# A change to a kernel

A Trainium2 kernel in raw Bass. Each change is traced through the code before it is run; then its result is given, and at the end why.

## The inputs

From the reference program:

~~~python
kernel_name = 'mk_adj_preln_d4_adj_r2_c4ac04'
~~~

The reference program's inputs, by name, type and shape:

~~~text
x: float32 [64, 128, 256]
adj: int32 [128, 128]
L0_gnn_Wq: float32 [256, 256]
L0_gnn_bq: float32 [256]
L0_gnn_Wk: float32 [256, 256]
L0_gnn_bk: float32 [256]
L0_gnn_Wv: float32 [256, 256]
L0_gnn_bv: float32 [256]
L0_gnn_Wo: float32 [256, 256]
L0_gnn_bo: float32 [256]
L1_gnn_W: float32 [256, 512]
L1_gnn_b: float32 [256]
L2_gnn_W_heads: float32 [4, 256, 256]
L2_gnn_a_heads: float32 [4, 512]
L2_gnn_W_out: float32 [1024, 256]
L2_gnn_a_out: float32 [512]
L2_gnn_w1: float32 [256, 256]
L2_gnn_b1: float32 [256]
L2_gnn_w2: float32 [256, 256]
L2_gnn_b2: float32 [256]
L2_gnn_ln_gamma: float32 [256]
L2_gnn_ln_beta: float32 [256]
L3_gnn_W: float32 [256, 128]
L3_gnn_a: float32 [2, 128, 1]
~~~

## The kernel

This version passes the check below. Parts that the changes do not touch are left out, as marked.

~~~python
import numpy as np
import concourse.bass as bass
from concourse import mybir
from contextlib import ExitStack
FP32 = mybir.dt.float32
BF16 = mybir.dt.bfloat16
F32R = mybir.dt.float32r
INT32 = mybir.dt.int32
ALU = mybir.AluOpType
ACT = mybir.ActivationFunctionType
AX = mybir.AxisListType
N = 128
D = 256
KC = D // N
G = 2
H0, DH = 8, 32
# ... lines 17 to 26 left out
    def group(self, lag):
        g = self.t - lag
        there = not isinstance(g, int) or 0 <= g < self.groups
        return there, g, (self.phase - lag) % 2
# ... lines 31 to 41 left out
def positive(n):
    return not isinstance(n, int) or n > 0
def build_program(nc, x, adj, L0_gnn_Wq, L0_gnn_bq, L0_gnn_Wk, L0_gnn_bk, L0_gnn_Wv, L0_gnn_bv, L0_gnn_Wo,
# ... lines 45 to 53 left out
    with ctx:
        def sb(name, shape, dt=FP32):
            return ctx.enter_context(nc.sbuf_tensor(name, shape, dt))
        def sem(name):
            return ctx.enter_context(nc.semaphore(name))
        x_all = sb("x_all", [N, B, D])
        wh_f = sb("wh_f", [N, KC, DH])
# ... lines 61 to 64 left out
        ident = consts[:, 0:N]
# ... lines 66 to 68 left out
        ident_bf = sb("ident_bf", [N, N], BF16)
# ... lines 70 to 73 left out
        hide0 = sb("hide0", [N, 4, N], BF16)
# ... lines 75 to 80 left out
        bq_c = sb("bq_c", [N, KC])
# ... lines 82 to 101 left out
        probs = sb("probs", [N, 4, 4, N])
        probsT = sb("probsT", [N, 4, 4, N])
        negtop0 = sb("negtop0", [N, 4, 4])
        sum0 = sb("sum0", [N, 2, 4, 4])
        rsum0 = sb("rsum0", [N, 4, 4])
        rwide0 = sb("rwide0", [N, 4, 4 * DH])
# ... lines 108 to 132 left out
        with ExitStack() as early:
# ... lines 134 to 139 left out
            with ExitStack() as layer0:
                sb_0 = taker(layer0)
                wqT_hi, wqT_lo, wkT_hi, wkT_lo, wvT_hi, wvT_lo = [
# ... lines 143 to 145 left out
                hT_hi = sb_0("hT_hi", [N, KC, G, N], F32R)
                hT_lo = sb_0("hT_lo", [N, KC, G, N], F32R)
                qT = sb_0("qT", [N, KC, G, N])
                kT = sb_0("kT", [N, KC, G, N])
                v1 = sb_0("v1", [N, 2, G, H0, DH])
# ... lines 151 to 167 left out
        bank = [ctx.enter_context(nc.psum_tensor(f"bank{i}", [N, 512], FP32)) for i in range(8)]
        raw = probsT[:, :, :, :].rearrange("p a b n -> p (a b n)").rearrange("p (w c d) -> p w c d", w=4, c=2)
# ... lines 170 to 182 left out
        class Pre:
            def __init__(self, k):
# ... lines 185 to 187 left out
                self.bias = sem(f"bias{k}")
                self.x = sem(f"x_done{k}")
        pre = [Pre(k) for k in range(4)]
        def pre_dve(dve, k, at):
            there, g, p = at.group(-2)
            if not there:
                return
            s = pre[k]
            if k == 0:
                dve.wait_ge(x_loaded[p], (g - p) * 8 + 16)
            for c in range(G):
                last = nc.vector.bn_stats(st[:, p, c, :], x_all[:, bass.ds(g * G + c, 1), :].rearrange("p a d -> p (a d)"))
            last.then_inc(s.stats, 1)
        def stats_written(dve, k, at):
            there, g, p = at.group(-2)
            if there:
                dve.wait_ge(pre[k].stats, g * 2 + 1)
        def moments_dve(k, at):
            there, g, p = at.group(-2)
            if not there:
                return
            s = pre[k]
            for c in range(G):
                last = nc.vector.bn_aggr(mv[:, p, c, :], st[:, p, c, :])
            last.then_inc(s.stats, 1)
        def pre_pool(pool, k, at):
# ... lines 214 to 220 left out
            nc.gpsimd.tensor_tensor(var_eps[:, p, :], mv[:, p, :, 1], eps_tile[:, :], ALU.add).then_inc(s.norm, 1)
# ... lines 222 to 224 left out
            nc.gpsimd.tensor_tensor(mean_rstd[:, p, :], mv[:, p, :, 0], rstd[:, p, :], ALU.mult).then_inc(s.norm, 1)
            pool.wait_ge(s.norm, g * 4 + 3)
            nc.gpsimd.tensor_tensor(shift[:, p, :], mean_rstd[:, p, :], minus_one[:, :], ALU.mult).then_inc(s.norm, 1)
        def pre_act(act, k, at, lag=-1):
            there, g, p = at.group(lag)
            if not there:
                return
            s = pre[k]
            act.wait_ge(s.norm, g * 4 + 4)
            for c in range(G):
                last = nc.scalar.activation(h[:, p, c, :], x_all[:, bass.ds(g * G + c, 1), :].rearrange("p a d -> p (a d)"),
                                            ACT.Relu, bias=shift[:, p, c:c + 1], scale=rstd[:, p, c:c + 1])
            last.then_inc(s.h, 1)
        def x_group(g):
            return x_all[:, bass.ds(g * G, G), :]
        def bias_pool(pool, k, at, row):
            there, g, p = at.group(0)
            if not there:
                return
            pool.wait_ge(pre[k].h, g + 1)
            nc.gpsimd.tensor_tensor(x_group(g), x_group(g), row[:, :, :].broadcast_to([N, G, D]), ALU.add).then_inc(pre[k].bias, 1)
        hT0_hi = sem("hT0_hi")
        hT0_lo = sem("hT0_lo")
        hT0_full = sem("hT0_full")
        q_full = sem("q_full")
        k_full = sem("k_full")
        v_full = sem("v_full")
        q_ready = sem("q_ready")
# ... lines 253 to 258 stand in the diff
        pT0_act = sem("pT0_act")
        pT0_dve = sem("pT0_dve")
        av_full = sem("av_full")
        rsum0_step = sem("rsum0_step")
        rT_full = sem("rT_full")
        rT_ready = sem("rT_ready")
        aT_ready = sem("aT_ready")
        o_full = sem("o_full")
        hd_ready = sem("hd_ready")
        hdT_full = sem("hdT_full")
        w1_lo = sem("w1_lo")
        hdT_ready = [sem("hdT_hi_ready"), sem("hdT_lo_ready")]
        ahT_full = sem("ahT_full")
        ahT_ready = [sem("ahT_hi_ready"), sem("ahT_lo_ready")]
        o1_full = sem("o1_full")
        hT2_full = sem("hT2_full")
# ... lines 275 to 284 left out
        w_hi = sem("w_hi")
        w_lo = sem("w_lo")
# ... lines 287 to 333 left out
        def load(dst, src):
            FIRST_LOADS.append((dst, src))
# ... lines 336 to 339 left out
        for dst, src in ((bq_c, L0_gnn_bq), (bk_c, L0_gnn_bk), (bv_c, L0_gnn_bv), (b1_c, L2_gnn_b1)):
            load(dst[:, :], src)
        load(bo_row[:, 0, :], L0_gnn_bo.partition_broadcast(N))
        def load(dst, src):
            LATER_LOADS.append((dst, src))
        load(raw1[:, :, :], L1_gnn_W.rearrange("(c p) e -> p c e", p=N))
        for dst, src in ((degb_row, L1_gnn_b), (b2_row, L2_gnn_b2),
                         (gamma_row, L2_gnn_ln_gamma), (beta_row, L2_gnn_ln_beta)):
            load(dst[:, 0, :], src.partition_broadcast(N))
# ... lines 349 to 362 left out
        def _(sp):
            for dst, src in FIRST_LOADS:
                sp.dma_start(dst, src).then_inc(loads_done, 16)
            for g in range(2):
                sp.dma_start(x_group(g), x_d[:, g * G:(g + 1) * G, :]).then_inc(x_loaded[g], 16)
            for dst, src in LATER_LOADS:
                sp.dma_start(dst, src).then_inc(later_loads_done, 16)
# ... lines 370 to 378 left out
        def _(pool):
# ... lines 380 to 397 left out
            if PHASES > 2:
                pool.wait_ge(pre[1].x, NG)
                def step2(at):
                    there, g, p = at.group(4)
                    if there:
                        pool.wait_ge(y_step, g * 3 + 3)
                        nc.gpsimd.tensor_tensor(var_y[:, :], mv_y[:, :, 1], eps_tile[:, :], ALU.add).then_inc(y_norm, 1)
# ... lines 405 to 408 left out
                    if there:
                        pool.wait_ge(yn_ready, g + 1)
                        nc.gpsimd.tensor_tensor(y[:, :], y[:, :], gamma_row[:, :, :].broadcast_to([N, G, D]),
                                                ALU.mult).then_inc(yg_ready, 1)
                        pool.wait_ge(yg_ready, g + 1)
                        nc.gpsimd.tensor_tensor(x_group(g), x_group(g), y[:, :], ALU.add).then_inc(pre[2].x, 1)
                run_steps(pool, NG, step2, deepest=4)
            if PHASES > 3:
                pool.wait_ge(pre[2].x, NG)
                run_steps(pool, NG, lambda at: pre_pool(pool, 3, at), 4)
        @block.vector
        def _(dve):
            count = [0]
            def link(ins):
                count[0] += 1
                ins.then_inc(dve_setup, 1)
# ... lines 425 to 430 stand in the diff
                nc.vector.tensor_scalar(hide0[:, i, :], adj_f[:, :], 0.0, HIDE, ALU.is_equal, ALU.mult)
            link(nc.vector.tensor_scalar(edge[:, :], adj_f[:, :], 0.0, 0.0, ALU.not_equal, ALU.add, accum_out=edges[:, :]))
            link(nc.vector.reciprocal(poison[:, :], edges[:, :]))
            link(nc.vector.tensor_scalar(poison[:, :], poison[:, :], 0.0, None, ALU.mult))
            assert count[0] == MASKS_DONE
            for c in range(KC):
                link(nc.vector.tensor_scalar(bv_wide[:, c, :], ones[:, :], bv_c[:, c:c + 1], None, ALU.mult))
            assert count[0] == BV_DONE
            for i, dst in ((1, wkT_hi), (3, woT)):
                dve.wait_ge(weights_T, i + 1)
                nc.vector.tensor_copy(dst[:, :, :], bank[i][:, :].rearrange("p (c o) -> p c o", c=2)).then_inc(weights_dve, 1)
            dve.wait_ge(weights_act, 2)
            dve.wait_ge(weights_dve, 1)
            for i, lo, hi in ((0, wqT_lo, wqT_hi), (1, wkT_lo, wkT_hi), (2, wvT_lo, wvT_hi)):
                nc.vector.tensor_tensor(lo[:, :, :], bank[i][:, :].rearrange("p (c o) -> p c o", c=2), hi[:, :, :].bitcast(FP32),
# ... lines 446 to 451 left out
            link(nc.vector.tensor_tensor(bo_row[:, 0, :], bank[7][:, 0:D], bo_row[:, 0, :], ALU.add))
# ... lines 453 to 462 left out
            def late_part(i):
                if i == 0:
                    dve.wait_ge(later_loads_done, LATER_LOADED)
                    for k in range(4):
                        nc.vector.tensor_scalar(hide2[:, k, :], adj_f[:, :], 0.0, HIDE, ALU.is_le, ALU.mult)
                    late(nc.vector.reduce_sum(deg[:, :], adj_f[:, :], AX.X))
                    late(nc.vector.tensor_scalar(degb_row[:, 0, :], degb_row[:, 0, :], deg[:, :], None, ALU.mult))
                    late(nc.vector.tensor_scalar(neg3[:, :], adj_f[:, :], -1.0, 1.0, ALU.mult, ALU.add))
                    late(nc.vector.tensor_scalar(neg3[:, :], neg3[:, :], NEG, None, ALU.mult))
                if i in (1, 2):
                    s = i - 1
                    for hh in range(H2):
                        late(nc.vector.tensor_tensor(prod4, wh[:, :, hh, :], av[:, hh, s:s + 1, :].broadcast_to([N, KC, D]), ALU.mult))
                        late(nc.vector.reduce_sum(wh_f[:, :, s * H2 + hh], prod4, AX.X))
                if i in (0, 3):
                    s = i // 3
                    for k in (slice(0, H2), slice(H2, H2 * KC)):
                        late(nc.vector.tensor_tensor(prod8, wout[:, k, 0:D], a_out_rows[:, s:s + 1, :].broadcast_to([N, H2, D]), ALU.mult))
                        late(nc.vector.reduce_sum(wout[:, k, D + s], prod8, AX.X))
                if i == 3:
                    for s in range(2):
                        late(nc.vector.tensor_tensor(prod3, w3[:, :, 0:F3], a3_rows[:, s:s + 1, :].broadcast_to([N, KC, F3]), ALU.mult))
                        late(nc.vector.reduce_sum(w3[:, :, F3 + s], prod3, AX.X))
            def step0(at):
                f, g, p = at.group(0)
                b, gb, pb = at.group(1)
                z, gz, _ = at.group(2)
                def probs_T(r):
# ... lines 491 to 497 stand in the diff
                    nc.vector.tensor_tensor(x_group(gz), bank[2][:, :].rearrange("p (c d) -> p c d", c=G), x_group(gz),
                                            ALU.add).then_inc(pre[0].x, 1)
                if f:
                    dve.wait_ge(k_full, g + 1)
                    if positive(g):
                        dve.wait_ge(s0_full, g * 4)
                    for c in range(KC):
                        last = nc.vector.tensor_scalar(kT[:, c], bank[0][:, c * 256:(c + 1) * 256].rearrange("p (c n) -> p c n", c=G),
                                                       bk_c[:, c:c + 1], None, ALU.add)
# ... lines 507 to 554 stand in the diff
            assert late_count[0] == LATE_DONE
            def step1(at):
                pre_dve(dve, 1, at)
                f, g, p = at.group(0)
                b, gb, pb = at.group(1)
                stats_written(dve, 1, at)
                if f:
                    for ready, hi, lo, b0 in ((hdT_ready, hdT_hi, hdT_lo, 0), (ahT_ready, ahT_hi, ahT_lo, 2)):
                        dve.wait_ge(ready[0], g + 1)
                        nc.vector.tensor_tensor(lo[:, p], bank[b0 + p][:, :].rearrange("p (k c n) -> p k c n", k=KC, c=G),
                                                hi[:, p].bitcast(FP32), ALU.subtract).then_inc(ready[1], 1)
                moments_dve(1, at)
                n, gn, pn = at.group(-1)
                if n:
                    dve.wait_ge(pre[1].h, gn + 1)
                    if positive(gn - 1):
                        dve.wait_ge(hdT_full, gn - 1)
                    nc.vector.tensor_scalar(hd[:, pn], h[:, pn], deg[:, :], None, ALU.mult).then_inc(hd_ready, 1)
                if b:
                    dve.wait_ge(o1_full, gb + 1)
                    dve.wait_ge(pre[1].bias, gb + 1)
                    nc.vector.tensor_tensor(x_group(gb), bank[4 + pb][:, :].rearrange("p (c d) -> p c d", c=G), x_group(gb),
                                            ALU.add).then_inc(pre[1].x, 1)
# ... lines 578 to 584 left out
            def step2(at):
# ... lines 586 to 590 left out
                def elu_head(i):
                    dve.wait_ge(hd2_exp, gm * 4 + i + 1)
                    nc.vector.tensor_scalar(em[:, i % 2], em[:, i % 2], 1.0, -1.0, ALU.min, ALU.add).then_inc(hd2_elu, 1)
# ... lines 594 to 605 left out
                def soft(c):
                    dve.wait_ge(scores2, g * 2 + c + 1)
                    nc.vector.scalar_tensor_tensor(probs[:, c], probs[:, c], LEAK2, probs[:, c], ALU.mult, ALU.max).then_inc(soft2, 1)
                    dve.wait_ge(soft2, g * 4 + c * 2 + 1)
                    nc.vector.tensor_reduce(negtop2[:, c, :], probs[:, c], AX.X, ALU.max, negate=True).then_inc(soft2, 1)
                def normalise(c):
# ... lines 612 to 614 left out
                    nc.vector.tensor_tensor(probs[:, c], probs[:, c], rsum2[:, c, :].unsqueeze(2).broadcast_to([N, H2, N]),
                                            ALU.mult).then_inc(soft2n, 1)
# ... lines 617 to 621 left out
                if f:
# ... lines 623 to 625 left out
                    nc.vector.tensor_scalar(left[:, :], bank[0][0:64, 0:N], left_mul[0:64], left_add[0:64], ALU.mult, ALU.add)
                    nc.vector.tensor_scalar(right_rows[:, :], bank[0][0:64, 0:N], right_mul[0:64], right_add[0:64],
                                            ALU.mult, ALU.add).then_inc(lr_step, 1)
                    dve.wait_ge(lr_step, g * 2 + 1)
                    nc.vector.tensor_tensor(right[:, :, :], right_rows[:, :].unsqueeze(1).broadcast_to([64, H2, N]),
                                            head_rows[0:64], ALU.mult).then_inc(lr_step, 1)
# ... lines 632 to 635 left out
                if e:
# ... lines 637 to 639 left out
                    nc.vector.tensor_tensor(y[:, :], bank[7][:, :].rearrange("p (c d) -> p c d", c=G),
                                            b2_row[:, :, :].broadcast_to([N, G, D]), ALU.add).then_inc(y_step, 1)
# ... lines 642 to 662 left out
                if l:
                    dve.wait_ge(scores3, gl + 1)
                    nc.vector.scalar_tensor_tensor(t3[:, 0], t3[:, 0], LEAK2, t3[:, 0], ALU.mult, ALU.max).then_inc(top3, 1)
                    dve.wait_ge(top3, gl * 2 + 1)
                    nc.vector.tensor_reduce(negtop[:, :], t3[:, 0], AX.X, ALU.max, negate=True).then_inc(top3, 1)
                pre_dve(dve, 2, at)
                stats_written(dve, 2, at)
                if l:
# ... lines 671 to 673 left out
                    for c in range(G):
                        last = nc.vector.tensor_scalar(t3[:, 0, c, :], t3[:, 0, c, :], rsum3[:, c:c + 1], None, ALU.mult)
# ... lines 676 to 678 left out
                moments_dve(2, at)
# ... lines 680 to 683 left out
                if e:
                    dve.wait_ge(y_norm, ge * 2 + 2)
                    for c in range(G):
                        last = nc.vector.tensor_scalar(y[:, c, :], y[:, c, :], mv_y[:, c, 0:1], rstd_y[:, c:c + 1],
                                                       ALU.subtract, ALU.mult)
# ... lines 689 to 694 left out
                if l:
                    dve.wait_ge(at3_exp, gl + 1)
                    nc.vector.tensor_scalar(em3[:, :, :, :], em3[:, :, :, :], 1.0, -1.0, ALU.min, ALU.add).then_inc(at3_elu, 1)
# ... lines 698 to 702 left out
                if o2:
# ... lines 704 to 711 left out
                    for c in range(G):
                        last = nc.vector.tensor_scalar(diag[:, 0, c, :], ident, wh2[:, po, c, D + 1:D + 2], None, ALU.mult)
# ... lines 714 to 717 left out
                if isinstance(at.t, int) and at.t == 0:
                    for i, (lo, w, hi) in enumerate(((wh_lo, wh, wh_hi), (wout_lo, wout, wout_hi))):
                        dve.wait_ge(w_hi, i + 1)
                        nc.vector.tensor_tensor(flat(lo), flat(w), flat(hi).bitcast(FP32), ALU.subtract).then_inc(w_lo, 1)
# ... lines 722 to 724 left out
            def step3(at):
                n, gn, _ = at.group(-1)
# ... lines 727 to 729 left out
                pre_dve(dve, 3, at)
# ... lines 731 to 735 left out
                if m:
                    xs = x_all[:, bass.ds(gm * G, G), F3:D]
                    nc.vector.tensor_tensor(xs, xs, h3[:, at.quarter(1), :, 0:F3], ALU.add)
                stats_written(dve, 3, at)
                if e:
                    dve.wait_ge(rsum4, ge + 1)
                    for c in range(G):
                        xs = x_all[:, bass.ds(ge * G + c, 1), 0:F3].rearrange("p a d -> p (a d)")
                        last = nc.vector.scalar_tensor_tensor(xs, bank[4][:, c * F3:(c + 1) * F3], rsum3[:, c:c + 1], xs, ALU.mult, ALU.add)
                    last.then_inc(pre[3].x, 1)
                moments_dve(3, at)
                if m:
                    dve.wait_ge(scores4, gm + 1)
                    nc.vector.scalar_tensor_tensor(t3[:, pm], t3[:, pm], LEAK3, t3[:, pm], ALU.mult, ALU.max).then_inc(soft4, 1)
                    dve.wait_ge(soft4, gm * 3 + 1)
                    nc.vector.tensor_tensor(t3[:, pm], t3[:, pm], neg3[:, :].unsqueeze(1).broadcast_to([N, G, N]), ALU.add).then_inc(soft4, 1)
                if f:
# ... lines 753 to 755 left out
                    for c in range(G):
                        last = nc.vector.tensor_scalar(diag[:, p, c, :], ident, h3[:, at.quarter(0), c, F3 + 1:F3 + 2], None, ALU.mult)
                    last.then_inc(diag3, 1)
                if m:
                    dve.wait_ge(soft4, gm * 3 + 2)
                    nc.vector.tensor_reduce(negtop[:, :], t3[:, pm], AX.X, ALU.max, negate=True).then_inc(soft4, 1)
                if n:
                    dve.wait_ge(hT3_full, gn + 1)
                    if positive(gn):
                        dve.wait_ge(w3_full, gn)
                    nc.vector.tensor_copy(hT[:, :, :, :], bank[0][:, :].rearrange("p (k c n) -> p k c n", k=KC, c=G)).then_inc(hT3, 1)
            if PHASES > 3:
                dve.wait_ge(pre[2].x, NG)
                run_steps(dve, NG, step3, 4)
        @block.scalar
        def _(act):
            def step0(at):
                f, g, p = at.group(0)
                b, gb, pb = at.group(1)
                def probs_T(r):
# ... lines 776 to 789 stand in the diff
                    act.wait_ge(q_full, g + 1)
                    if positive(g):
# ... lines 792 to 828 stand in the diff
                act.wait_ge(weights_T, i + 1)
                nc.scalar.copy(dst[:, :, :], bank[i][:, :].rearrange("p (c o) -> p c o", c=2)).then_inc(weights_act, 1)
            run_steps(act, NG, step0)
            def step1(at):
                f, g, p = at.group(0)
                if f:
                    act.wait_ge(hdT_full, g + 1)
                    if positive(g - 1):
                        act.wait_ge(o1_full, g - 1)
                    nc.scalar.copy(hdT_hi[:, p], bank[p][:, :].rearrange("p (k c n) -> p k c n", k=KC, c=G)).then_inc(hdT_ready[0], 1)
                    act.wait_ge(ahT_full, g + 1)
                    nc.scalar.copy(ahT_hi[:, p], bank[2 + p][:, :].rearrange("p (k c n) -> p k c n", k=KC, c=G)).then_inc(ahT_ready[0], 1)
                n, gn, _ = at.group(-1)
                if n and positive(gn - 1):
                    act.wait_ge(ahT_full, gn - 1)
                pre_act(act, 1, at)
            if PHASES > 1:
                act.wait_ge(pre[0].x, NG)
                act.wait_ge(weights_T, 6)
                nc.scalar.copy(adjT[:, :], bank[6][:, 0:N]).then_inc(weights_act, 1)
                for i in range(2):
                    act.wait_ge(weights_T, 7 + i)
                    nc.scalar.copy(w1T_hi[:, i * 2:i * 2 + 2, :], bank[4 + i][:, :].rearrange("p (c o) -> p c o", c=2)).then_inc(weights_act, 1)
                run_steps(act, NG, step1)
            def step2(at):
# ... lines 854 to 857 left out
                def high_agg(i):
# ... lines 859 to 862 left out
                    nc.scalar.copy(aggT_hi[:, dc, :, c, :], bank[3 + (2 + i) % 4][:, :].rearrange("p (h n) -> p h n", h=H2)).then_inc(agg_hi, 1)
                def exp_head(i):
# ... lines 865 to 867 left out
                    nc.scalar.activation(em[:, i % 2], bank[3 + i % 2][:, :].rearrange("p (k n) -> p k n", k=KC),
                                         ACT.Exp).then_inc(hd2_exp, 1)
                def high_head(i, gm):
# ... lines 871 to 873 left out
                    nc.scalar.copy(headsT_hi[:, i].rearrange("p k c n -> p k (c n)"), em[:, i % 2]).then_inc(hd2_hi, 1)
                def scores_out(c):
# ... lines 876 to 878 left out
                    nc.scalar.activation(probs[:, c], bank[1 + c][:, :].rearrange("p (h n) -> p h n", h=H2),
                                         ACT.Identity).then_inc(scores2, 1)
                def exp_scores(c):
                    act.wait_ge(soft2, g * 4 + c * 2 + 2)
                    for hh in range(H2):
                        last = nc.scalar.activation(probs[:, c, hh, :], probs[:, c, hh, :], ACT.Exp, bias=negtop2[:, c, hh:hh + 1],
                                                    accum_out=sum2[:, c, hh:hh + 1])
                    last.then_inc(exp2, 1)
                def probs_T(c):
                    act.wait_ge(pT2_full, gm * 2 + c + 1)
                    if positive(gm) and c == 0:
                        act.wait_ge(agg_full, gm * 4)
                    nc.scalar.copy(probsT[:, c], bank[3 + c][:, :].rearrange("p (h n) -> p h n", h=H2)).then_inc(pT2_ready, 1)
                if m:
                    probs_T(0)
                if o2:
                    high_head(3, go)
                if m:
                    probs_T(1)
                    if not positive(gm):
                        act.wait_ge(w_lo, 2)
# ... lines 900 to 909 left out
                if l:
# ... lines 911 to 915 left out
                    for c in range(G):
                        last = nc.scalar.activation(t3[:, 0, c, :], bank[7][:, c * N:(c + 1) * N], ACT.Identity,
                                                    bias=wh2[:, pl, c, D:D + 1])
# ... lines 919 to 921 left out
                if l:
                    act.wait_ge(top3, gl * 2 + 2)
                    for c in range(G):
                        last = nc.scalar.activation(t3[:, 0, c, :], t3[:, 0, c, :], ACT.Exp, bias=negtop[:, c:c + 1],
# ... lines 926 to 933 left out
                if l:
# ... lines 935 to 937 left out
                    nc.scalar.copy(p3T[:, :, :], bank[7][:, 0:G * N].rearrange("p (c n) -> p c n", c=G)).then_inc(pT3_ready, 1)
# ... lines 939 to 941 left out
                if l:
# ... lines 943 to 945 left out
                    nc.scalar.activation(em3[:, :, :, :], bank[7][:, :].rearrange("p (k c n) -> p k c n", k=KC, c=G),
                                         ACT.Exp).then_inc(at3_exp, 1)
                if o2:
# ... lines 949 to 951 left out
                    nc.scalar.copy(wh2[:, po, 0, :], bank[5][:, 0:D + 2]).then_inc(wh2_act, 1)
                n, gn, _ = at.group(-1)
                if n and positive(gn - 1):
                    act.wait_ge(agg_full, (gn - 1) * 4)
                pre_act(act, 2, at)
                if n and not positive(gn):
                    act.wait_ge(late_setup, LATE_DONE)
                    for hi, w in ((wh_hi, wh), (wout_hi, wout)):
                        nc.scalar.copy(flat(hi), flat(w)).then_inc(w_hi, 1)
# ... lines 961 to 963 left out
                if l:
# ... lines 965 to 967 left out
                    for c in range(KC):
                        last = nc.scalar.activation(uT[:, c], bank[7][:, c * 256:(c + 1) * 256].rearrange("p (c n) -> p c n", c=G),
                                                    ACT.Relu, bias=b1_c[:, c:c + 1])
# ... lines 971 to 974 left out
            def step3(at):
# ... lines 976 to 978 left out
                if m:
# ... lines 980 to 982 left out
                    for c in range(G):
                        last = nc.scalar.activation(t3[:, pm, c, :], bank[2][:, c * N:(c + 1) * N], ACT.Identity,
                                                    bias=h3[:, at.quarter(1), c, F3:F3 + 1])
                    last.then_inc(scores4, 1)
                if l:
# ... lines 988 to 990 left out
                    nc.scalar.copy(p3T[:, :, :], bank[3][:, 0:G * N].rearrange("p (c n) -> p c n", c=G)).then_inc(pT4_ready, 1)
                if f:
# ... lines 993 to 995 left out
                    nc.scalar.copy(h3[:, at.quarter(0)], bank[1][:, 0:G * (F3 + 2)].rearrange("p (c d) -> p c d", c=G)).then_inc(h3_ready, 1)
                n, gn, _ = at.group(-1)
                if n and positive(gn - 1):
                    act.wait_ge(hT3_full, gn - 1)
                pre_act(act, 3, at)
                if m:
# ... lines 1002 to 1004 left out
                    for c in range(G):
                        last = nc.scalar.activation(t3[:, pm, c, :], t3[:, pm, c, :], ACT.Exp, bias=negtop[:, c:c + 1],
# ... lines 1007 to 1012 left out
        def _(pe):
            pe.wait_ge(loads_done, LOADED)
            for i in range(4):
                for k in range(KC):
                    for c in range(KC):
                        last = nc.tensor.transpose(bank[i][:, (k * KC + c) * N:(k * KC + c + 1) * N], raw[:, i, c, k * N:(k + 1) * N], ident)
                last.then_inc(weights_T, 1)
            pe.wait_ge(dve_setup, BV_DONE)
            pe.wait_ge(weights_dve, 2)
            for k in range(KC):
                last = nc.tensor.matmul(bank[7][:, 0:D], bv_wide[:, k, :], woT[:, k, :], start=(k == 0), stop=(k == KC - 1))
            last.then_inc(weights_T, 1)
            pe.wait_ge(weights_dve, 7)
            pe.wait_ge(dve_setup, BO_DONE)
            def transpose_group(dst, src):
                for k in range(KC):
                    for c in range(G):
                        last = nc.tensor.transpose(dst[:, (k * G + c) * N:(k * G + c + 1) * N], src[:, c, k * N:(k + 1) * N], ident)
                return last
            def step0(at):
# ... lines 1033 to 1040 stand in the diff
                                                        src[:, k].rearrange("p c n -> p (c n)"),
                                                        start=(k == 0 and w is w_hi and src is hT_hi), stop=(k == KC - 1 and src is hT_lo))
                    return last
                def values(c):
                    for k in range(KC):
                        for src, w in ((hT_hi, wvT_hi), (hT_hi, wvT_lo), (hT_lo, wvT_hi)):
                            last = nc.tensor.matmul(bank[1][:, c * D:(c + 1) * D], src[:, k, c, :], w[:, k, :],
                                                    start=(k == 0 and src is hT_hi and w is wvT_hi), stop=(k == KC - 1 and src is hT_lo))
                    return last
                def probs_T(r):
                    pe.wait_ge(p0_ready, gb * 4 + r + 1)
                    if positive(gb) and r == 0:
# ... lines 1053 to 1070 stand in the diff
                        for k in range(KC):
                            for src, w in ((att0T_hi, woT_hi), (att0T_hi, woT_lo), (att0T_lo, woT_hi)):
                                last = nc.tensor.matmul(bank[2][:, c * D:(c + 1) * D], src[:, k, c, :], w[:, k, :],
                                                        start=(k == 0 and src is att0T_hi and w is woT_hi),
# ... lines 1075 to 1110 stand in the diff
                            for r in range(4):
# ... lines 1112 to 1130 stand in the diff
                b, gb, pb = at.group(1)
                if f:
                    pe.wait_ge(hd_ready, g + 1)
                    if positive(g - 1):
                        pe.wait_ge(hdT_ready[1], g - 1)
                    transpose_group(bank[p], hd[:, p]).then_inc(hdT_full, 1)
                    if positive(g - 1):
                        pe.wait_ge(ahT_ready[1], g - 1)
                    for k in range(KC):
                        for c in range(G):
                            last = nc.tensor.matmul(bank[2 + p][:, (k * G + c) * N:(k * G + c + 1) * N], h[:, p, c, k * N:(k + 1) * N],
                                                    adjT[:, :], start=True, stop=True)
                    last.then_inc(ahT_full, 1)
                if b:
                    pe.wait_ge(hdT_ready[1], gb + 1)
                    pe.wait_ge(ahT_ready[1], gb + 1)
                    if positive(gb - 1):
                        pe.wait_ge(pre[1].x, gb - 1)
                    for c in range(G):
                        for k in range(2 * KC):
                            src_hi, src_lo = (src[:, pb, k % KC, c, :] for src in ((hdT_hi, hdT_lo) if k < KC else (ahT_hi, ahT_lo)))
                            o = bank[4 + pb][:, c * D:(c + 1) * D]
# ... lines 1153 to 1156 left out
            if PHASES > 1:
                pe.wait_ge(pre[0].x, NG)
                pe.wait_ge(later_loads_done, LATER_LOADED)
                nc.tensor.transpose(bank[6][:, 0:N], adj_f[:, :], ident).then_inc(weights_T, 1)
                for i in range(2):
                    for k in range(KC):
                        for c in range(KC):
                            last = nc.tensor.transpose(bank[4 + i][:, (k * KC + c) * N:(k * KC + c + 1) * N],
                                                       raw1[:, c, (i * KC + k) * N:(i * KC + k + 1) * N], ident)
# ... lines 1166 to 1169 left out
            def step2(at):
# ... lines 1171 to 1175 left out
                def agg(i):
# ... lines 1177 to 1181 left out
                    nc.tensor.matmul(bank[3 + (2 + i) % 4][:, :], h[:, pm, c, dc * N:(dc + 1) * N],
                                     probsT[:, c].rearrange("p h n -> p (h n)"), start=True, stop=True).then_inc(agg_full, 1)
# ... lines 1184 to 1208 left out
                if m:
                    for c in range(G):
# ... lines 1211 to 1213 left out
                        for hh in range(H2):
                            last = nc.tensor.transpose(bank[3 + c][:, hh * N:(hh + 1) * N], probs[:, c, hh, :], ident)
# ... lines 1216 to 1225 left out
                if e:
                    pe.wait_ge(u_ready, ge + 1)
                    for c in range(G):
                        for k in range(KC):
                            nc.tensor.matmul(bank[7][:, c * D:(c + 1) * D], uT[:, k, c, :], ffn2[:, k, :], start=(k == 0), stop=False)
                        for k in range(KC):
                            last = nc.tensor.matmul(bank[7][:, c * D + k * N:c * D + (k + 1) * N], outT[:, k, c, :], ident,
# ... lines 1233 to 1236 left out
                if f:
# ... lines 1238 to 1240 left out
                    for c in range(G):
                        nc.tensor.matmul(bank[1 + c][:, :], ident_bf[:, :], hide2[:, :, :], start=True, stop=False)
                    for c in range(G):
                        rows = slice(c * 32, (c + 1) * 32)
                        nc.tensor.matmul(bank[1 + c][:, :], left[rows, :], right[rows].rearrange("p h n -> p (h n)"),
# ... lines 1246 to 1249 left out
                if l:
# ... lines 1251 to 1253 left out
                    nc.tensor.matmul(bank[7][:, 0:G * N], ident_bf[:, :], hide2[:, 0:G, :], start=True, stop=False)
# ... lines 1255 to 1259 left out
                if m:
                    if not positive(gm):
                        pe.wait_ge(w_lo, 2)
# ... lines 1263 to 1265 left out
                if l:
                    pe.wait_ge(p3_ready, gl + 1)
                    for c in range(G):
                        last = nc.tensor.transpose(bank[7][:, c * N:(c + 1) * N], t3[:, 0, c, :], ident)
# ... lines 1270 to 1298 left out
            def step3(at):
                n, gn, pn = at.group(-1)
# ... lines 1301 to 1309 left out
                if l:
# ... lines 1311 to 1313 left out
                    for c in range(G):
                        last = nc.tensor.transpose(bank[3][:, c * N:(c + 1) * N], t3[:, pl, c, :], ident)
# ... lines 1316 to 1332 left out
                if n:
                    pe.wait_ge(pre[3].h, gn + 1)
                    if positive(gn):
                        pe.wait_ge(hT3, gn)
# ... lines 1337 to 1365 left out
~~~

## The check

Each version is built for the chip and then run in the instruction-level simulator with its race detector on. The run must end, and the outputs must be finite and agree with the reference within bounds. A version can fail by a data race, a semaphore race, a deadlock, NaN or inf, wrong values, a read of memory that it has not written, or a refusal by the build. The simulator fills memory that was never written with NaN and refuses most reads of bytes that still belong to an earlier tile.

## Change 1, to the kernel above

~~~diff
--- before.py
+++ after.py
@@ -253,6 +253,7 @@
         k_ready = sem("k_ready")
         v_ready = sem("v_ready")
         s0_full = sem("s0_full")
+        masked0 = sem("masked0")
         top0_step = sem("top0_step")
         p0_ready = sem("p0_ready")
         pT0_full = sem("pT0_full")
@@ -425,6 +426,7 @@
                 dve.wait_ge(dve_setup, count[0])
             dve.wait_ge(loads_done, LOADED)
             dve.wait_ge(pool_setup, 1)
+            nc.vector.tensor_scalar(bq_c[:, :], bq_c[:, :], float(DH) ** -0.5, None, ALU.mult)
             link(nc.vector.tensor_copy(adj_f[:, :], adj_i[:, :]))
             nc.vector.tensor_copy(ident_bf[:, :], ident)
             for i in range(4):
@@ -491,7 +493,16 @@
                     dve.wait_ge(pT0_full, gb * 4 + r + 1)
                     if positive(gb) and r == 1:
                         dve.wait_ge(av_full, gb)
-                    nc.vector.tensor_copy(probsT[:, r], bank[3][:, :].rearrange("p (k n) -> p k n", k=4)).then_inc(pT0_dve, 1)
+                    nc.vector.tensor_copy(probsT[:, r], bank[3 if r == 1 else 2][:, :].rearrange("p (k n) -> p k n", k=4)).then_inc(pT0_dve, 1)
+                def top(r):
+                    dve.wait_ge(masked0, g * 4 + r + 1)
+                    nc.vector.tensor_reduce(negtop0[:, r, :], probs[:, r], AX.X, ALU.max, negate=True).then_inc(top0_step, 1)
+                def masked(r):
+                    if positive(g):
+                        dve.wait_ge(pT0_full, g * 4 - 3 + r)
+                    dve.wait_ge(s0_full, g * 4 + r + 1)
+                    nc.vector.tensor_tensor(probs[:, r], bank[4 + r][:, :].rearrange("p (k n) -> p k n", k=4),
+                                            hide0[:, :, :], ALU.add).then_inc(masked0, 1)
                 if z:
                     dve.wait_ge(o_full, gz + 1)
                     dve.wait_ge(pre[0].bias, gz + 1)
@@ -507,48 +518,50 @@
                     last.then_inc(k_ready, 1)
                 if b:
                     probs_T(1)
-                pre_dve(dve, 0, at)
-                stats_written(dve, 0, at)
-                if b:
                     dve.wait_ge(p0_ready, gb * 4 + 4)
                     if positive(gb):
                         dve.wait_ge(rT_full, gb)
                     nc.vector.reciprocal(rsum0[:, :, :], sum0[:, pb]).then_inc(rsum0_step, 1)
-                moments_dve(0, at)
-                if b:
                     dve.wait_ge(rsum0_step, gb * 2 + 1)
                     nc.vector.tensor_scalar(rwide0[:, :, :].rearrange("p i (r e) -> p (i r) e", e=DH),
                                             rsum0[:, :, :].rearrange("p i r -> p (i r)").unsqueeze(2).broadcast_to([N, 4 * 4, DH]),
                                             poison[:, :], None, ALU.add).then_inc(rsum0_step, 1)
+                if f:
+                    if positive(g):
+                        dve.wait_ge(p0_ready, g * 4)
+                    masked(0)
+                    masked(1)
+                    top(0)
+                    masked(2)
+                    top(1)
+                if b:
                     probs_T(3)
                 n, gn, _ = at.group(-1)
+                if f:
+                    masked(3)
                 if n:
                     dve.wait_ge(hT0_hi, gn + 1)
                     nc.vector.tensor_tensor(hT_lo[:, :, :, :], bank[0][:, :].rearrange("p (k c n) -> p k c n", k=KC, c=G),
                                             hT_hi[:, :, :, :].bitcast(FP32), ALU.subtract).then_inc(hT0_lo, 1)
+                if f:
+                    top(2)
                 if b:
                     dve.wait_ge(av_full, gb + 1)
                     dve.wait_ge(rT_ready, gb + 1)
-                    if positive(gb):
-                        dve.wait_ge(o_full, gb)
                     nc.vector.tensor_tensor(att0T[:, :, :, :], bank[2][:, :].rearrange("p (k c n) -> p k c n", k=KC, c=G),
                                             rsumT[:, :, :, :], ALU.mult).then_inc(aT_ready, 1)
                     dve.wait_ge(aT_ready, gb * 3 + 1)
+                    if positive(gb):
+                        dve.wait_ge(o_full, gb)
                     nc.vector.tensor_copy(att0T_hi[:, :, :, :], att0T[:, :, :, :]).then_inc(aT_ready, 1)
                     dve.wait_ge(aT_ready, gb * 3 + 2)
                     nc.vector.tensor_tensor(att0T_lo[:, :, :, :], att0T[:, :, :, :], att0T_hi[:, :, :, :].bitcast(FP32),
                                             ALU.subtract).then_inc(aT_ready, 1)
-                def top(r):
-                    dve.wait_ge(s0_full, g * 4 + r + 1)
-                    nc.vector.tensor_reduce(negtop0[:, r, :], bank[4 + r][:, :].rearrange("p (k n) -> p k n", k=4), AX.X,
-                                            ALU.max, negate=True).then_inc(top0_step, 1)
-                    dve.wait_ge(top0_step, g * 8 + 2 * r + 1)
-                    nc.vector.tensor_scalar(negtop0[:, r, :], negtop0[:, r, :], float(DH) ** -0.5, None, ALU.mult).then_inc(top0_step, 1)
-                if f:
-                    if positive(g):
-                        dve.wait_ge(p0_ready, g * 4)
-                    for r in range(4):
-                        top(r)
+                pre_dve(dve, 0, at)
+                stats_written(dve, 0, at)
+                if f:
+                    top(3)
+                moments_dve(0, at)
                 if isinstance(at.t, int) and 0 <= at.t < 4:
                     late_part(at.t)
             run_steps(dve, NG, step0)
@@ -776,14 +789,12 @@
                     act.wait_ge(pT0_full, gb * 4 + r + 1)
                     if positive(gb) and r == 0:
                         act.wait_ge(av_full, gb)
-                    nc.scalar.copy(probsT[:, r], bank[2][:, :].rearrange("p (k n) -> p k n", k=4)).then_inc(pT0_act, 1)
+                    nc.scalar.copy(probsT[:, r], bank[2 - r // 2][:, :].rearrange("p (k n) -> p k n", k=4)).then_inc(pT0_act, 1)
                 def exp(r, g, p):
-                    act.wait_ge(top0_step, g * 8 + r * 2 + 2)
-                    if positive(g) and r == 0:
-                        act.wait_ge(pT0_full, g * 4)
+                    act.wait_ge(top0_step, g * 4 + r + 1)
                     for i in range(4):
-                        last = nc.scalar.activation(probs[:, r, i, :], bank[4 + r][:, i * N:(i + 1) * N], ACT.Exp,
-                                                    bias=negtop0[:, r, i:i + 1], scale=float(DH) ** -0.5,
+                        last = nc.scalar.activation(probs[:, r, i, :], probs[:, r, i, :], ACT.Exp,
+                                                    bias=negtop0[:, r, i:i + 1],
                                                     accum_out=sum0[:, p, i, r:r + 1])
                     last.then_inc(p0_ready, 1)
                 if f:
@@ -792,37 +803,36 @@
                         act.wait_ge(s0_full, g * 4)
                     for c in range(KC):
                         last = nc.scalar.activation(qT[:, c], bank[1][:, c * 256:(c + 1) * 256].rearrange("p (c n) -> p c n", c=G),
-                                                    ACT.Identity, bias=bq_c[:, c:c + 1])
+                                                    ACT.Identity, bias=bq_c[:, c:c + 1], scale=float(DH) ** -0.5)
                     last.then_inc(q_ready, 1)
                 if b:
-                    exp(2, gb, pb)
+                    exp(3, gb, pb)
                     probs_T(0)
-                    exp(3, gb, pb)
+                    probs_T(2)
                 n, gn, _ = at.group(-1)
+                if n and positive(gn - 1):
+                    act.wait_ge(hT0_full, gn - 1)
+                pre_act(act, 0, at)
+                if f:
+                    exp(0, g, p)
+                if n:
+                    act.wait_ge(hT0_full, gn + 1)
+                    if positive(gn):
+                        act.wait_ge(v_full, gn)
+                    nc.scalar.copy(hT_hi[:, :, :, :], bank[0][:, :].rearrange("p (k c n) -> p k c n", k=KC, c=G)).then_inc(hT0_hi, 1)
                 if f:
                     act.wait_ge(v_full, g + 1)
                     if positive(g - 1):
                         act.wait_ge(av_full, g - 1)
                     nc.scalar.copy(v1[:, p, :, :, :].rearrange("p c h e -> p (c h e)"), bank[1][:, :]).then_inc(v_ready, 1)
                 if b:
-                    probs_T(2)
-                if n:
-                    act.wait_ge(hT0_full, gn + 1)
-                    if positive(gn):
-                        act.wait_ge(v_full, gn)
-                    nc.scalar.copy(hT_hi[:, :, :, :], bank[0][:, :].rearrange("p (k c n) -> p k c n", k=KC, c=G)).then_inc(hT0_hi, 1)
-                if b:
                     act.wait_ge(rT_full, gb + 1)
                     if positive(gb):
                         act.wait_ge(aT_ready, gb * 3 - 2)
                     nc.scalar.copy(rsumT[:, :, :, :], bank[3][:, :].rearrange("p (k c n) -> p k c n", k=KC, c=G)).then_inc(rT_ready, 1)
-                ahead, ga, _ = at.group(-2)
-                if ahead and positive(ga - 1):
-                    act.wait_ge(hT0_full, ga - 1)
-                pre_act(act, 0, at, -2)
-                if f:
-                    exp(0, g, p)
+                if f:
                     exp(1, g, p)
+                    exp(2, g, p)
             act.wait_ge(pool_setup, 1)
             act.wait_ge(loads_done, LOADED)
             for i, dst in ((0, wqT_hi), (2, wvT_hi)):
@@ -1033,8 +1043,8 @@
                 f, g, p = at.group(0)
                 b, gb, pb = at.group(1)
                 z, gz, _ = at.group(2)
-                def project_T(dst, w_hi, w_lo):
-                    for o in range(KC):
+                def project_T(dst, w_hi, w_lo, parts=(0, 1)):
+                    for o in parts:
                         for k in range(KC):
                             for w, src in ((w_hi, hT_hi), (w_lo, hT_hi), (w_hi, hT_lo)):
                                 last = nc.tensor.matmul(dst[:, o * G * N:(o + 1) * G * N], w[:, k, o * N:(o + 1) * N],
@@ -1053,18 +1063,28 @@
                         pe.wait_ge(pre[0].x, gb)
                     if positive(gb) and r == 1:
                         pe.wait_ge(rT_ready, gb)
-                    if r == 2:
+                    if r == 2 and f:
+                        pe.wait_ge(q_ready, g + 1)
+                    if r == 3:
                         pe.wait_ge(pT0_act, gb * 2 + 1)
-                    if r == 3:
-                        pe.wait_ge(pT0_dve, gb * 2 + 1)
                     for k in range(4):
-                        last = nc.tensor.transpose(bank[2 + r % 2][:, k * N:(k + 1) * N], probs[:, r, k, :], ident)
+                        last = nc.tensor.transpose(bank[(2, 3, 1, 2)[r]][:, k * N:(k + 1) * N], probs[:, r, k, :], ident)
                     last.then_inc(pT0_full, 1)
+                def scores(k):
+                    for c in range(G):
+                        for r in range(4):
+                            i = k * G + c
+                            rows = slice(r * DH, (r + 1) * DH)
+                            last = nc.tensor.matmul(bank[4 + r][:, i * N:(i + 1) * N], qT[rows, k, c, :], kT[rows, k, c, :],
+                                                    start=True, stop=True)
+                            if i == KC * G - 1:
+                                last.then_inc(s0_full, 1)
                 if f:
                     pe.wait_ge(hT0_lo, g + 1)
                     if positive(g):
                         pe.wait_ge(v_ready, g)
                     project_T(bank[1], wqT_hi, wqT_lo).then_inc(q_full, 1)
+                    project_T(bank[0], wkT_hi, wkT_lo, (0,))
                 if z:
                     pe.wait_ge(aT_ready, gz * 3 + 3)
                     for c in range(G):
@@ -1075,36 +1095,40 @@
                                                         stop=(k == KC - 1 and src is att0T_lo))
                     last.then_inc(o_full, 1)
                 if f:
-                    project_T(bank[0], wkT_hi, wkT_lo).then_inc(k_full, 1)
+                    project_T(bank[0], wkT_hi, wkT_lo, (1,)).then_inc(k_full, 1)
                 if b:
                     probs_T(0)
                     probs_T(1)
-                if f:
+                    probs_T(2)
+                if f:
+                    if positive(g):
+                        pe.wait_ge(masked0, g * 4)
+                    pe.wait_ge(k_ready, g + 1)
                     pe.wait_ge(q_ready, g + 1)
+                    scores(0)
+                    scores(1)
+                if f:
+                    if positive(g):
+                        pe.wait_ge(pT0_act, g * 2)
                     values(0)
                     values(1).then_inc(v_full, 1)
-                if b:
-                    probs_T(2)
-                    probs_T(3)
                 n, gn, pn = at.group(-1)
                 if n:
                     pe.wait_ge(pre[0].h, gn + 1)
                     if positive(gn):
                         pe.wait_ge(k_ready, gn)
                     transpose_group(bank[0], h[:, pn]).then_inc(hT0_full, 1)
-                if f:
-                    if positive(g):
-                        pe.wait_ge(p0_ready, g * 4)
-                    for r in range(4):
-                        nc.tensor.matmul(bank[4 + r][:, :], ident_bf[:, :], hide0[:, :, :], start=True, stop=False)
                 if b:
+                    probs_T(3)
                     pe.wait_ge(rsum0_step, gb * 2 + 2)
-                    pe.wait_ge(pT0_dve, gb * 2 + 2)
+                    pe.wait_ge(pT0_dve, gb * 2 + 1)
                     for i in range(KC * G):
                         last = nc.tensor.transpose(bank[3][:, i * N:(i + 1) * N], rwide0[:, i, :], ident)
                     last.then_inc(rT_full, 1)
+                if b:
                     pe.wait_ge(v_ready, gb + 1)
                     pe.wait_ge(pT0_act, gb * 2 + 2)
+                    pe.wait_ge(pT0_dve, gb * 2 + 2)
                     for k in range(KC):
                         for c in range(G):
                             i = k * G + c
@@ -1112,19 +1136,6 @@
                                 last = nc.tensor.matmul(bank[2][r * DH:(r + 1) * DH, i * N:(i + 1) * N], v1[:, pb, c, k * 4 + r, :],
                                                         probsT[:, r, i, :], start=True, stop=True)
                     last.then_inc(av_full, 1)
-                def scores(k):
-                    for c in range(G):
-                        for r in range(4):
-                            i = k * G + c
-                            rows = slice(r * DH, (r + 1) * DH)
-                            last = nc.tensor.matmul(bank[4 + r][:, i * N:(i + 1) * N], qT[rows, k, c, :], kT[rows, k, c, :],
-                                                    start=False, stop=(i == KC * G - 1))
-                            if i == KC * G - 1:
-                                last.then_inc(s0_full, 1)
-                if f:
-                    pe.wait_ge(k_ready, g + 1)
-                    scores(0)
-                    scores(1)
             run_steps(pe, NG, step0)
             def step1(at):
                 f, g, p = at.group(0)
~~~

### Trace

1. The diff in order.
   - New semaphore `masked0`.
   - `bq_c` is scaled in place on the vector queue.
   - Vector `probs_T` reads bank 3 for r=1 and bank 2 for r=3. New `masked(r)` puts bank 4+r plus `hide0` into `probs[:, r]`. `top(r)` now reads `probs` and makes one `top0_step` increment instead of two.
   - The vector step is reordered: reciprocal and rwide earlier, `pre_dve`/`moments_dve` at the end, and the `o_full` wait moved below the `att0T` product.
   - Scalar `probs_T` reads bank 2 for r=0 and bank 1 for r=2. `exp` works in place on `probs`. `qT` gets the scale. `exp(2)` moves one step earlier. `pre_act` goes from lag -2 to -1.
   - Tensor queue: `project_T` gains parts; transposes go to banks (2,3,1,2); scores use `start=True` and the mask matmul is gone; waits change.

2. Does `bq_c` reach the reader scaled and ordered? The vector queue has done `dve.wait_ge(loads_done, LOADED)`. The next `link` increments and waits `dve_setup`. The scalar read follows `q_full`, which follows `hT0_lo`, incremented much later on the vector queue. The result is scale·q + scale·bq, so the scores carry the factor once. `exp` and `top` both dropped it. Consistent.

3. Is `masked` legal? It has one PSUM input, one BF16 SBUF input and an FP32 SBUF output; the Trainium skill's PSUM page allows VectorE one tensor input from PSUM. `hide0` is written before the linked `edge` instruction, whose increment the same queue waits for. `HIDE` itself is left out; it is now added unscaled to scaled scores, so masking is relatively stronger than before.

4. `probs` in place, g=1. `masked(0)` waits `pT0_full` 1 and `masked(3)` waits 4: transpose r of group 0 has finished reading. `p0_ready` 4 was waited, so exp of group 0 is done. `top(r)` waits `masked0` 4+r+1; `exp(r)` waits `top0_step` 4+r+1. Increment order is 0,1,2,3 for both semaphores. The removed `pT0_full` wait in `exp` is reached through `masked`. `negtop0` reuse is covered by `p0_ready` g·4. `sum0[p]` was last read by a reciprocal one step earlier, before this `top` on the vector queue.

5. Banks 4 to 7: `scores` waits `masked0` g·4, four per group, so every old read is over. With `start=True` each matmul overwrites its own columns; clearing bits leaves other columns' data alone, as the skill's PSUM page states. No group accumulates any more. The four row strips go to four separate banks. `s0_full` gets four increments in bank order, on i=3, and MATMULs complete in program order.

6. Bank 1, middle trip. q is written after `v_ready` g; scalar reads it and raises `q_ready` g+1; the r=2 transpose waits for that. Scalar copies it, `pT0_act` becomes gb·2+2 = g·2, which `values` waits for. Then `v_full`, the copy, and `v_ready` before the next q. In the drain step `f` is false and the `q_ready` wait is absent: could the transpose overwrite unread v? It waits `p0_ready` gb·4+3, from `exp(2)`, issued on scalar after the v1 copy. ScalarE is strict FIFO by the skill, so the v copy precedes it. Closed.

7. Bank 2: r=0 waits `pre[0].x` gb, the output read. r=3 waits `pT0_act` gb·2+1, the scalar copy of r=0. The av matmuls wait `pT0_dve` gb·2+2, the vector copy of r=3. The next output projection waits `aT_ready` gz·3+3. Bank 3: r=1 waits `rT_ready` gb; the reciprocal transposes wait `pT0_dve` gb·2+1. Reader indices match (2,3,1,2): scalar `2 - r // 2` gives 2 and 1, vector gives 3 and 2.

8. Bank 0: k part 0 is written after `hT0_lo` g+1, when both readers of the transposes are done. Part 1 starts only after part 0 has finished accumulating, so clearing the bank's bits costs nothing. The next transposes wait `k_ready`. `att0T_hi` keeps its `o_full` wait before its write; `att0T` itself is not read by the tensor queue in the printed lines.

9. Prologue and `pre_act`. Stats for group 0 run at t=-2, `pre_act` for group 0 at t=-1. `h[p]` reuse waits `hT0_full` gn-1, so group gn-2 has been transposed. Could vector overwrite `mv[p]` while Pool reads group g-2? At step g-2 vector has already waited `hT0_hi` for group g-1, which follows the Pool results of that group. Lines 214 to 220 of `pre_pool` are left out; the default lag -1 is the one phase 1 uses with the same helper.

10. Deadlock, step t. Tensor runs q, k part 0, output, k part 1, then r=0, 1, 2, using exp 0 to 2 of the previous step. Scalar runs qT, then `exp(3, gb)` whose `top(3)` is in the previous vector step, then copies r=0 and r=2, then `pre_act`. Tensor scores need only `k_ready`, `q_ready` and old `masked0`. Vector then masks 0 to 2. `probs_T(3)` on vector needs the tensor r=3 transpose, behind values (fed by `pT0_act`) and the h transposes (fed by `pre_act`); neither needs vector at that point. Scalar `exp(0)` needs `top(0)`, already issued earlier. `hT_hi` then frees `hT_lo`, then `top(2)`; rsumT needs `rT_full`, fed by the earlier rwide. Scalar `exp(2)` gets `top(2)`. `top(3)` is used next step. No cycle. At t=0 all b and z parts are skipped and `positive(0)` drops the old waits.

11. The riskiest new access is the r=2 transpose into bank 1 in the drain step, closed by `p0_ready` gb·4+3 behind the v1 copy. Next is the in-place `probs`, closed by `pT0_full` g·4-3+r. No printed line leaves an access open, and the arithmetic is unchanged. What remains is aliasing in the left-out lines. The forecast is that it passes.

Verdict before the run: it passes the check (chance of passing: 83 in 100).

### Result

The version passed the check. It also gave the right result on a Trainium2 chip.

## Why change 1 passed

A near version failed with a data race:

~~~text
RaceCondition: Single-core race (core 0)
READ(probsT) without proper synchronization with prior op WRITE(probsT) which is Activation instruction #801, but this READ is only synchronized with Activation instructions through #800.
Prior Instruction I-3757 : ACT TensorCopy wait:S[pT0_full]>=127 out=[dt.float32@probsT_set+1024:[[2048, 128], [1, 512]]] in=[dt.float32@bank1_set:[[512, 128], [1, 512]]]  update:S[pT0_act]++1
[cut]
~~~

From that version to this one:

~~~diff
--- before.py
+++ after.py
@@ -1128,4 +1128,5 @@
                 if b:
                     pe.wait_ge(v_ready, gb + 1)
+                    pe.wait_ge(pT0_act, gb * 2 + 2)
                     pe.wait_ge(pT0_dve, gb * 2 + 2)
                     for k in range(KC):
~~~

The easiest place to break is the drain pass of `step0`, where `b` holds and `f` does not. The av matmuls read all of `probsT[:, r, i, :]`. Slices 0 and 2 come from scalar copies, two `pT0_act` increments per group. In passes with `f`, the new wait before `values`, `pe.wait_ge(pT0_act, g * 2)`, equals gb·2+2, so the tensor queue already knows that the r=2 copy landed. Without `f`, the only earlier wait is r=3's `gb * 2 + 1`, met by the r=0 copy. The line kept before the av matmuls, `pe.wait_ge(pT0_act, gb * 2 + 2)`, closes it.

The near version differs by that line alone. Its message names the r=2 copy: `probsT_set+1024` is 2·512, the source is `bank1_set`, and `pT0_full` >= 127 is gb·4+3 with gb=31. The reader is synchronized only through #800, likely the r=0 copy, which `probs_T(0)` issues just before `probs_T(2)`. That group 31 is the drain group is likely too, since the wait at `values` covers the others. The rule, from the message and the code: each read must be ordered after its own writer, here by a wait reaching that writer's increment. The kernel before the change held the same line.

The trace in hindsight. The forecast was right. Steps 6 and 7 came closest: step 6 saw that the drain pass lacks `f`, but applied this to bank 1 only. Step 7 listed the av matmuls' `pT0_dve` wait for r=3 and left out their `pT0_act` gb·2+2 wait, so the read of slice 2 of `probsT`, the near version's fault, was never closed.

One statement is false. Step 11: "the arithmetic is unchanged". `hide0` used to be multiplied by `float(DH) ** -0.5` inside `exp` and is now added unscaled, as step 3 itself says. The check's pass shows that the values stay within bounds.

Step 9 left `pre_pool` lines unseen, and step 11 left aliasing open; the simulator run reported no fault from either.

To carry over. When a reordering makes an older semaphore wait look covered by a new wait inside an `if f` block, check the drain pass where `f` is false, and match each slice read to the increment of its own writer.
